# A change to a kernel

A Trainium2 kernel in raw Bass. Each change is traced through the code before it is run; then its result is given, and at the end why.

## The inputs

From the reference program:

~~~python
kernel_name = 'mk_gnn_resnorm_d4_gnn_r64_02f18a'
~~~

The reference program's inputs, by name, type and shape:

~~~text
x: float32 [100000, 64]
src: int32 [50000]
dst: int32 [50000]
edge_attr_32: float32 [50000, 32]
edge_attr_64: float32 [50000, 64]
edge_type_10: int32 [50000]
L0_gnn_W1: float32 [64, 128]
L0_gnn_b1: float32 [128]
L0_gnn_W2: float32 [128, 64]
L0_gnn_b2: float32 [64]
L1_gnn_W_out: float32 [64, 64]
L1_gnn_b_out: float32 [64]
L1_gnn_attn_w: float32 [128]
L1_gnn_res_W: float32 [64, 64]
L1_gnn_res_b: float32 [64]
L2_gnn_relation_weight: float32 [10, 64, 64]
L2_gnn_res_fc_w: float32 [64, 64]
L2_gnn_res_fc2_w: float32 [64, 64]
L3_gnn_mW1: float32 [160, 128]
L3_gnn_mb1: float32 [128]
L3_gnn_mW2: float32 [128, 64]
L3_gnn_mb2: float32 [64]
L3_gnn_uW1: float32 [128, 128]
L3_gnn_ub1: float32 [128]
L3_gnn_uW2: float32 [128, 64]
L3_gnn_ub2: float32 [64]
~~~

## The kernel

This version passes the check below. Parts that the changes do not touch are left out, as marked.

~~~python
from contextlib import ExitStack
import concourse.bass as bass
from concourse import mybir
F32 = mybir.dt.float32
BF16 = mybir.dt.bfloat16
I32 = mybir.dt.int32
ALU = mybir.AluOpType
ACT = mybir.ActivationFunctionType
AX_X = mybir.AxisListType.X
P = 128
NODES = 100000
EDGES = 50000
D = 64
# ... lines 14 to 19 left out
BLOCKS = 98
# ... lines 21 to 24 left out
TILES = 4
EDGE_BLOCK = TILES * P
# ... lines 27 to 36 left out
CHUNK = 14
AHEAD = 6
class Signal:
# ... lines 40 to 44 left out
    def part(self, n, k):
        return self.base + self.step * n + k
    def done(self, n):
        return self.part(n, self.step)
    def end_phase(self):
        self.base += self.step * self.turns
class Step:
# ... lines 52 to 55 left out
    def done(self, n):
        return self.of.part(n, self.k)
# ... lines 58 to 63 left out
    def done(self, n):
        return self.base[n % self.depth] + self.step * (n // self.depth + 1)
    def end_phase(self):
        self.base = [b + self.step * len(range(k, self.turns, self.depth)) for k, b in enumerate(self.base)]
class Signals:
    def __init__(self, ctx, nc):
        self.ctx, self.nc, self.made, self.used = ctx, nc, {}, []
        self.phase = 0
    def get(self, name, step=1, turns=BLOCKS):
        if name not in self.made:
            self.made[name] = Signal(self.ctx, self.nc, name)
        signal = self.made[name]
        signal.step, signal.turns = step, turns
        self.used.append(signal)
        return signal
# ... lines 79 to 94 left out
    def one(self):
        self.count += 1
        return self.sem, 1
# ... lines 98 to 100 left out
def over_turns(*stages):
    for turn in range(max(lag + blocks for _, lag, blocks in stages)):
        for stage, lag, blocks in stages:
            if 0 <= turn - lag < blocks:
                stage(turn - lag)
# ... lines 106 to 108 left out
def build(nc, ctx, ins, out):
    sig = Signals(ctx, nc)
    def sem(name):
        return ctx.enter_context(nc.semaphore(name))
    def sb(c, name, shape, dt=F32):
        return c.enter_context(nc.sbuf_tensor(f"{name}_{sig.phase}", shape, dt))
# ... lines 115 to 136 left out
    ident = sb(ctx, "ident", [P, P])
    ones = sb(ctx, "ones", [P, P])
# ... lines 139 to 146 left out
    b1_col = sb(ctx, "b1_col", [HID, 1])
    w2 = sb(ctx, "w2", [HID, D])
    w2_cen = sb(ctx, "w2_cen", [HID, W1])
# ... lines 150 to 163 stand in the diff
    m_w2u = sb(ctx, "m_w2u", [HID, HID])
    u_w1_2 = sb(ctx, "u_w1_2", [P, HID])
    u_w1_low = sb(ctx, "u_w1_low", [P, HID])
# ... lines 167 to 186 left out
    def row(v):
# ... lines 188 to 190 left out
    with ExitStack() as c:
# ... lines 192 to 255 left out
        small_t = pb(c, "small_t", [1, 2, BLOCKS])
        back_t = pb(c, "back_t", [BLOCKS, 2])
        made_t = [pb(c, f"made_t{k}", [P, 512]) for k in range(2)]
# ... lines 259 to 267 left out
        with nc.Block() as block:
            @block.gpsimd
            def _(pool):
# ... lines 271 to 275 left out
                nc.gpsimd.memset(ident[:, :], 0.0).then_inc(ident_set, 1)
                pool.wait_ge(ident_set, 1)
                nc.gpsimd.affine_select(out=ident[:, :], in_=ident[:, :], compare_op=ALU.not_equal, fill=1.0,
# ... lines 279 to 282 left out
            def _(dve):
# ... lines 284 to 287 left out
                vec.memset(ones[:, :], 1.0).then_inc(*v.one())
                vec.memset(ones3[:, :], 1.0).then_inc(*v.one())
                vec.memset(eps[:, :], EPS).then_inc(*v.one())
                vec.memset(cen_pair[:, :, :], 0.0).then_inc(tiles_cleared, 1)
                vec.memset(fc1_pair[:, :], 0.0).then_inc(tiles_cleared, 1)
                vec.memset(res_pair[:, :, :], 0.0).then_inc(tiles_cleared, 1)
# ... lines 294 to 303 stand in the diff
                vec.tensor_copy(edge_n[:, :], edge_ni[:, :]).then_inc(*v.one())
                vec.tensor_tensor(same[0][:, :], dst_c[:, :], prev_c[:, :], ALU.is_equal).then_inc(*v.one())
                vec.tensor_tensor(same[1][:, :], dst_c[:, :], next_c[:, :], ALU.is_equal).then_inc(*v.one())
# ... lines 307 to 334 left out
                vec.tensor_tensor_scan(carried[:, 0, 1:BLOCKS + 1], ones[0:1, 0:BLOCKS], small_t[:, 0, :], 0.0,
                                       ALU.mult, ALU.max).then_inc(*v.one())
                vec.tensor_tensor_scan(carried[:, 1, 0:BLOCKS][:, ::-1], ones[0:1, 0:BLOCKS], small_t[:, 1, :][:, ::-1],
# ... lines 338 to 414 left out
                vec.tensor_scalar(mb2_all[:, :], ones[0:D, 0:9], mb2_col[:, 0:1], None, ALU.mult).then_inc(*v.one())
# ... lines 416 to 421 left out
                vec.tensor_scalar(v1_all[:, :], ones[:, :], scores[:, 0:1], None, ALU.mult).then_inc(*v.one())
                made["v1"] = v.count
                vec.tensor_copy(score_cols[D:P, CHUNK - 1:CHUNK], scores[D:P, 1:2]).then_inc(*v.one())
                vec.tensor_copy(score_bias[:, :], scores[:, 2:3]).then_inc(*v.one())
                for half in range(2):
                    k = slice(half * D, half * D + D)
                    vec.tensor_scalar(cen2[k, 0:D], ident[k, k], -1.0 / D, None, ALU.add).then_inc(*v.one())
                    vec.tensor_tensor(res2[k, :], res2[k, :], ident[k, k], ALU.add).then_inc(*v.one())
# ... lines 430 to 449 left out
                vec.tensor_tensor(product[:, 0, :], cen2[:, 0:D], made_t[0][:, 0:D], ALU.mult).then_inc(*v.one())
                vec.tensor_tensor(product[:, 1, :], w2_cen[:, 0:D], made_t[0][:, 0:D], ALU.mult).then_inc(*v.one())
                vec.tensor_tensor(product[0:9, 2, :], cen9[:, 0, :], made_t[0][0:9, 0:D], ALU.mult).then_inc(*v.one())
# ... lines 453 to 458 left out
                settle()
                for half in range(2):
                    k = slice(half * D, half * D + D)
# ... lines 462 to 469 stand in the diff
                settle()
                for half in range(2):
                    k = slice(half * D, half * D + D)
                    vec.scalar_tensor_tensor(out=slope[k, :], in0=made_t[1][k, 0:D], scalar=SLOPE, in1=ident[k, k],
# ... lines 474 to 484 left out
                vec.tensor_copy(m_w2t[:, :], made_t[1][0:D, 128:256]).then_inc(*v.one())
                made["w2t"] = v.count
                for k in range(3):
                    vec.tensor_tensor(half9[:, k:k + 1], ident[0:9, k:k + 1], ident[0:9, k + 3:k + 4], ALU.add).then_inc(*v.one())
                vec.tensor_copy(part9_b[:, 0, :], long9[:, :]).then_inc(*v.one())
                settle()
                vec.tensor_tensor(pick9[:, :], half9[:, :], ident[0:9, 6:9], ALU.add).then_inc(*v.one())
# ... lines 492 to 516 left out
                vec.tensor_copy(m_w2u[:, :], made_t[0][:, 128:256]).then_inc(*v.one())
                settle()
            @block.sync
            def _(sp):
# ... lines 521 to 524 left out
                index_moves = [
                    (dst_c[0:FULL, :], lines(dst[0:main])), (dst_c[FULL:BLOCKS, 0:LEFT], row(dst[main:EDGES])),
                    (prev_c[0:1, 1:EDGE_BLOCK], row(dst[0:EDGE_BLOCK - 1])),
                    (prev_c[1:FULL, :], lines(dst[EDGE_BLOCK - 1:main - 1])),
                    (prev_c[FULL:BLOCKS, 0:LEFT + 1], row(dst[main - 1:EDGES])),
                    (next_c[0:FULL, :], lines(dst[1:main + 1])), (next_c[FULL:BLOCKS, 0:LEFT - 1], row(dst[main + 1:EDGES])),
                    (src_c[0:FULL, :], lines(src[0:main])), (src_c[FULL:BLOCKS, 0:LEFT], row(src[main:EDGES])),
                    (type_c[0:FULL, :], lines(types[0:main])), (type_c[FULL:BLOCKS, 0:LEFT], row(types[main:EDGES])),
# ... lines 533 to 580 left out
            def _(pe):
# ... lines 582 to 596 left out
                nc.tensor.matmul(made_t[0][:, 0:D], v1_all[0:D, :], ident[0:D, 0:D], start=True, stop=True).then_inc(tensor_steps, 1)
# ... lines 598 to 604 left out
                nc.tensor.matmul(made_t[1][0:9, 256:384], mb2_all[:, :], u_w1b[:, :], start=True, stop=True).then_inc(tensor_steps, 1)
                pe.wait_ge(vector_steps, made["w2t"])
                nc.tensor.matmul(made_t[0][:, 128:256], m_w2t[:, :], u_w1b[:, :], start=True, stop=True).then_inc(tensor_steps, 1)
# ... lines 608 to 626 left out
    class Nodes:
# ... lines 628 to 698 left out
        def turn(self, pe, n):
            pe.wait_ge(self.loaded[n], self.loaded.done(n))
            if n >= 1:
                pe.wait_ge(self.copied[n - 1], self.copied.done(n - 1))
# ... lines 703 to 705 left out
        def project(self, pe, n):
            pe.wait_ge(self.copied[n], self.copied.done(n))
# ... lines 708 to 727 left out
        def sum_up(self, pe, n):
            if self.gcn:
                pe.wait_ge(self.conv_copied[n], self.conv_copied.done(n))
            elif self.layer == "attention":
                pe.wait_ge(self.copied[n], self.copied.done(n))
# ... lines 733 to 739 left out
            def pair(q):
                return slice(q * P, (q + 1) * P)
            if self.gcn:
                for g in range(2):
                    nc.tensor.matmul(to[:, g, 0:4 * W1], ones3[:, :], b2_wide[:, :, :].rearrange("k j d -> k (j d)"),
                                     start=False, stop=False, skip_group_check=True)
                    for q in (2 * g, 2 * g + 1):
                        at = 2 * (q - 2 * g)
                        last = nc.tensor.matmul(to[:, g, at * W1:(at + 2) * W1], rows_s[:, pair(q)],
                                                cen_pair[:, :, :].rearrange("k j d -> k (j d)"), start=False, stop=True,
                                                skip_group_check=True)
            else:
# ... lines 752 to 755 left out
                for q in range(ROWS // 2):
# ... lines 757 to 766 left out
                    nc.tensor.matmul(to[:, pair(q)], rows_s[:, pair(q)], cen_pair[:, :, 0:D], start=False, stop=False,
                                     skip_group_check=True)
# ... lines 769 to 772 left out
        def copy(self, act, n):
# ... lines 774 to 776 left out
            nc.scalar.activation(self.turned_s[:, n % 4, :], self.turned_t[:, :], ACT.Copy).then_inc(self.copied[n], 1)
        def widen(self, act, n):
# ... lines 779 to 781 left out
            nc.scalar.activation(self.wide[:, n % AHEAD, :, 0:D], self.rows[:, n % AHEAD], ACT.Copy).then_inc(self.widened[n], 1)
        def bend(self, act, n):
# ... lines 784 to 836 left out
    def own_phase():
        with ExitStack() as c:
# ... lines 839 to 846 left out
            with nc.Block() as block:
# ... lines 848 to 892 left out
                def _(act):
                    def copy(n):
                        nodes.copy(act, n)
                    def bend(n):
# ... lines 897 to 937 left out
    def slot_phase():
        with ExitStack() as c:
            nodes = Nodes(c, "attention")
            placed = sem("slots_placed")
            with nc.Block() as block:
# ... lines 943 to 967 left out
                def _(act):
                    def copy(n):
# ... lines 970 to 1065 left out
    def first_conv_phase():
        with ExitStack() as c:
# ... lines 1068 to 1073 left out
            scan = sb(c, "a_scan", [P, 2, EDGE_BLOCK])
# ... lines 1075 to 1088 left out
            with nc.Block() as block:
# ... lines 1090 to 1136 left out
                def _(pe):
# ... lines 1138 to 1145 left out
                    def project(n):
# ... lines 1147 to 1151 left out
                        nc.tensor.matmul(hidden_t[:, :], w1_2[:, :], scan[:, n % 2, :], start=False, stop=True).then_inc(projected[n], 1)
# ... lines 1153 to 1168 left out
                def _(act):
                    def bend(n):
# ... lines 1171 to 1227 left out
    def second_conv_phase():
        with ExitStack() as c:
# ... lines 1230 to 1234 left out
            scan = sb(c, "b_scan", [P, 2, EDGE_BLOCK])
# ... lines 1236 to 1242 left out
            with nc.Block() as block:
# ... lines 1244 to 1280 left out
                def _(pe):
# ... lines 1282 to 1289 left out
                    def add_up(n):
# ... lines 1291 to 1295 left out
                        for t in range(TILES):
                            k = slice(t * P, (t + 1) * P)
                            nc.tensor.matmul(to[:, t, :], root[:, (n // GROUP) % 2, place_of(block_of(n))][:, k], split9[:, V_B2:V_B2 + W1], start=(t == 0), stop=False,
                                             skip_group_check=True)
                            last = nc.tensor.matmul(to[:, t, :], scan[:, n % 2, k], cen2[:, :], start=False, stop=True,
                                                    skip_group_check=True)
# ... lines 1302 to 1357 left out
    class Softmax:
# ... lines 1359 to 1385 left out
            vector, tensor, scalar = sig.get("f_vector", V_STEPS, n), sig.get("f_tensor", 5, n), sig.get("f_scalar", 4, n)
# ... lines 1387 to 1397 left out
        def row_of(self, n):
            j = n % self.chunk
            return self.chunk - 1 - j if self.back else j
# ... lines 1401 to 1421 left out
        def slide(self, columns, n):
            at = CHUNK - 1 - self.row_of(n)
            return columns[:, at:at + self.chunk]
        def load_first(self, sp):
            sp.dma_start(self.row_low_row[:, :], row(row_low[self.k])).then_inc(self.first_in[0], 16)
# ... lines 1427 to 1436 left out
        def keep(self, act, c, func, bias):
            act.wait_ge(self.scored[c], self.scored.done(c))
            if c >= 1:
                act.wait_ge(self.belows[c - 1], self.belows.done(c - 1))
            if bias is not None:
                nc.scalar.activation(self.score[:, :], self.score_t[:, :], func, bias=bias).then_inc(self.kept[c], 1)
            else:
                nc.scalar.activation(self.score[:, :], self.score_t[:, :], func).then_inc(self.kept[c], 1)
        def raise_rows(self, dve, c):
            dve.wait_ge(self.kept[c], self.kept.done(c))
# ... lines 1447 to 1462 left out
        def run_peaks(self, dve, c):
# ... lines 1464 to 1474 left out
            nc.vector.tensor_tensor_scan(self.run(self.afters_of(self.peaks, c)), self.run(self.row_low_row[:, first:first + self.chunk]),
                                         self.run(self.small_t[0:1, 0:self.chunk]), before, ALU.add, ALU.max).then_inc(self.peaks_run[c], 1)
# ... lines 1477 to 1480 left out
        def enter_peaks(self, dve, c):
            dve.wait_ge(self.peak_back[c], self.peak_back.done(c))
            nc.vector.tensor_copy(self.entry(), self.small_t[0:self.chunk, 16:17]).then_inc(self.entered[c], 1)
# ... lines 1484 to 1531 left out
        def copy_fades(self, dve, c):
            dve.wait_ge(self.sums_turned[c], self.sums_turned.done(c))
            nc.vector.tensor_copy(self.fades[:, c, :], self.small_t[0:1, 32:32 + self.chunk]).then_inc(self.fades_copied[c], 1)
        def run_totals(self, dve, c):
# ... lines 1536 to 1544 left out
            nc.vector.tensor_tensor_scan(self.run(self.afters_of(self.totals, c)), self.run(self.fades[:, c, :]),
                                         self.run(self.small_t[0:1, 48:48 + self.chunk]), before, ALU.mult, ALU.add).then_inc(self.totals_run[c], 1)
# ... lines 1547 to 1550 left out
        def enter_totals(self, dve, c):
            dve.wait_ge(self.total_back[c], self.total_back.done(c))
            nc.vector.tensor_copy(self.small[:, c % 2, 3:4], self.small_t[0:self.chunk, 64:65]).then_inc(self.total_entered[c], 1)
# ... lines 1554 to 1593 left out
        def after(self, lag, stage, eng):
            def at_chunk_end(n):
                if n % self.chunk == self.chunk - 1:
                    stage(eng, n // self.chunk)
            return at_chunk_end, lag, BLOCKS
    def attention_phase():
        X = CHUNK + 11
        RING, SCANS = X + 4, X + 4
        with ExitStack() as c:
# ... lines 1603 to 1608 left out
            scan = sb(c, "t_scan", [P, SCANS, EDGE_BLOCK])
# ... lines 1610 to 1612 left out
            score_kept, weighed = sig.get("score_kept"), sig.get("weighed")
            turned, scanned = sig.get("turned", 1, BLOCKS + X), sig.get("scanned", 1, BLOCKS + X)
            cleared = sem("t_cleared")
            with nc.Block() as block:
                @block.gpsimd
                def _(pool):
                    def gather(n):
                        if n >= RING:
                            pool.wait_ge(weighed[n - RING], weighed.done(n - RING))
                        if n >= RING:
                            pool.wait_ge(score_kept[n - RING], score_kept.done(n - RING))
# ... lines 1624 to 1632 left out
                def _(sp):
# ... lines 1634 to 1642 left out
                    def load_betas(b):
                        sp.wait_ge(soft.beta_out[b // CHUNK], soft.beta_out.done(b // CHUNK))
# ... lines 1645 to 1655 left out
                def _(pe):
# ... lines 1657 to 1667 left out
                    def match(n):
                        pe.wait_ge(scanned[n], scanned.done(n))
                        if n % CHUNK == 0:
                            if n // CHUNK - 1 >= 0:
                                pe.wait_ge(soft.kept[n // CHUNK - 1], soft.kept.done(n // CHUNK - 1))
                        nc.tensor.matmul(soft.score_t[:, :], soft.slide(score_cols, n), scan[:, n % SCANS, :],
                                         start=(n % CHUNK == 0), stop=False, skip_group_check=True)
                        if n % CHUNK == CHUNK - 1:
                            k = n // CHUNK
                            pe.wait_ge(score_kept[n], score_kept.done(n))
                            for t in range(TILES):
                                last = nc.tensor.matmul(soft.score_t[:, t * P:(t + 1) * P], source_score[:, k % 2, t, :], ident[:, :],
                                                        start=False, stop=True, skip_group_check=True)
                            last.then_inc(soft.scored[k], 1)
                    def add_up(b):
# ... lines 1683 to 1687 left out
                        nc.tensor.matmul(to[:, :, :], ones3[:, :], out_wide[:, :, :], start=True, stop=False, skip_group_check=True)
                        for t in range(TILES):
                            k = slice(t * P, (t + 1) * P)
                            nc.tensor.matmul(to[:, t, :], scan[:, n % SCANS, k], w_out_cen[:, :], start=False, stop=False,
                                             skip_group_check=True)
                            last = nc.tensor.matmul(to[:, t, :], scan[:, b % SCANS, k], res_pair[:, 1, :], start=False, stop=True,
                                                    skip_group_check=True)
                        last.then_inc(norm.summed[b], 1)
                    def turn_shares(eng, k):
                        soft.turn_shares(eng, k, weighed, (k - 1) * CHUNK - 1)
                    over_turns((turn, 1, BLOCKS + X), (add_up, X + 2, BLOCKS), (match, 2, BLOCKS),
                               soft.after(4, soft.turn_ends, pe), soft.after(5, soft.turn_peaks, pe),
                               soft.after(8, soft.turn_sums, pe), soft.after(9, soft.turn_totals, pe),
                               soft.after(11, turn_shares, pe))
                @block.scalar
                def _(act):
                    def keep_score(n):
                        act.wait_ge(gathered[n], gathered.done(n))
                        if n >= 2 * CHUNK:
                            if n // CHUNK - 2 >= 0:
                                act.wait_ge(soft.scored[n // CHUNK - 2], soft.scored.done(n // CHUNK - 2))
                        nc.scalar.activation(source_score[:, (n // CHUNK) % 2, :, n % CHUNK], got[:, n % RING, :, D],
                                             ACT.Copy).then_inc(score_kept[n], 1)
                    def keep_chunk(eng, k):
                        soft.keep(eng, k, ACT.Gelu, score_bias[0:CHUNK, 0:1])
# ... lines 1713 to 1716 left out
                    over_turns((roots, X + 3, BLOCKS), (squares, X + 2, BLOCKS), (keep_score, 1, BLOCKS),
                               soft.after(3, keep_chunk, act), soft.after(7, soft.weigh, act))
                @block.vector
                def _(dve):
                    nc.vector.memset(rows[:, :, :, :], 0.0).then_inc(cleared, 1)
                    nc.vector.memset(scan[0:D, :, :], 0.0).then_inc(cleared, 1)
                    dve.wait_ge(cleared, 2)
                    def weigh(b):
                        n = b + X
                        dve.wait_ge(soft.shares_turned[b // CHUNK], soft.shares_turned.done(b // CHUNK))
# ... lines 1727 to 1729 left out
                        nc.vector.tensor_tensor(rows[:, n % 3, :, 0:D], got[:, b % RING, :, 0:D],
                                                soft.share_t[(b // CHUNK) % 2][:, :, b % CHUNK:b % CHUNK + 1].to_broadcast([P, TILES, D]),
                                                ALU.mult).then_inc(weighed[b], 1)
                    def sum_up(n):
# ... lines 1734 to 1740 left out
                        if n >= SCANS:
                            dve.wait_ge(norm.summed[n - SCANS], norm.summed.done(n - SCANS))
# ... lines 1743 to 1745 left out
                        carry = scan[k, (n - 1) % SCANS, EDGE_BLOCK - 1:EDGE_BLOCK] if n else 0.0
                        nc.vector.tensor_tensor_scan(scan[k, n % SCANS, :], keep[k, n % 4, :], rows_t[n % 2][k, :], carry,
# ... lines 1748 to 1756 left out
                    over_turns((invert, X + 3, BLOCKS), (weigh, X, BLOCKS), (sum_up, 1, BLOCKS + X), (mask, X + 3, BLOCKS),
                               (scale, X + 3, BLOCKS), (powers, X + 2, BLOCKS),
                               soft.after(4, soft.raise_rows, dve), soft.after(5, soft.run_peaks, dve),
                               soft.after(6, soft.enter_peaks, dve), soft.after(6, soft.raise_all, dve), soft.after(6, soft.soften, dve),
                               soft.after(8, soft.sum_rows, dve), soft.after(9, soft.copy_fades, dve),
                               soft.after(9, soft.run_totals, dve), soft.after(10, soft.enter_totals, dve),
                               soft.after(10, soft.sum_all, dve), soft.after(10, soft.share_out, dve))
            sig.end_phase()
    def relation_phase():
        CH = 7
        X = CH + 8
        RING, SCANS = X + 4, X + 6
        with ExitStack() as c:
            soft = Softmax(c, CH, True, False)
# ... lines 1771 to 1774 left out
            scan = sb(c, "r_scan", [P, SCANS, EDGE_BLOCK])
            masked = sb(c, "r_masked", [P, 2, PAIRS, EDGE_BLOCK])
            half = sb(c, "r_half", [P, 3, EDGE_BLOCK], BF16)
            pick = sb(c, "r_pick", [P, 4, EDGE_BLOCK], BF16)
            feats = sb(c, "r_feats", [P, 3, TILES, 2, D])
# ... lines 1780 to 1786 stand in the diff
            rows_t = pb(c, "r_rows_t", [P, EDGE_BLOCK])
            both_t = pb(c, "r_both_t", [P, EDGE_BLOCK])
            source_t = pb(c, "r_source_t", [P, EDGE_BLOCK])
            own_t = pb(c, "r_own_t", [P, EDGE_BLOCK])
            out_t = pb(c, "r_out_t", [P, EDGE_BLOCK])
            gathered = sig.landing("gathered", TILES)
            own_in, same_in, beta_in = sig.landing("own_in"), sig.landing("same_in"), sig.landing("beta_in")
            feats_in, half_in, pick_in = sig.landing("feats_in", 4), sig.landing("half_in", 1), sig.landing("pick_in", 2)
            weighed = sig.get("weighed")
# ... lines 1796 to 1806 stand in the diff
                    def gather(n):
                        if n >= RING:
                            pool.wait_ge(weighed[n - RING], weighed.done(n - RING))
# ... lines 1810 to 1817 left out
                    over_turns((gather, 0, BLOCKS))
                @block.sync
                def _(sp):
# ... lines 1821 to 1853 left out
                    def load_betas(m):
                        sp.wait_ge(soft.beta_out[m // CH], soft.beta_out.done(m // CH))
                        sp.wait_ge(scanned[m + X - 3], scanned.done(m + X - 3))
                        sp.dma_start(keep[0:D, (m + X) % 3, :], flags_of(betas[1], block_of(m), D)).then_inc(beta_in[m], 16)
                    def load_soft(n):
                        if n % CH == 0:
                            soft.load(sp, n // CH)
                    def store(n):
                        norm.store(sp, n, of_slots(x3_table, block_of(n)))
                    over_turns((load, 0, BLOCKS), (load_feats, 0, BLOCKS), (load_soft, 1, BLOCKS), soft.after(9, soft.store_betas, sp),
# ... lines 1864 to 1866 left out
                def _(pe):
                    def turn(n):
# ... lines 1869 to 1875 left out
                        for t in range(TILES):
                            last = nc.tensor.transpose(rows_t[:, t * P:(t + 1) * P], rows[:, n % 3, t, :], ident[:, :])
                        last.then_inc(turned[n], 1)
                    def join(n):
                        pe.wait_ge(gathered[n], gathered.done(n))
                        pe.wait_ge(copied[n], copied.done(n))
                        for t in range(TILES):
                            last = nc.tensor.transpose(both_t[0:D, t * P:(t + 1) * P], got[:, n % RING, t, :], ident[:, :])
                        last.then_inc(joined[n], 1)
                    def project(n):
# ... lines 1886 to 1888 left out
                        for t in range(TILES):
                            nc.tensor.matmul(own_t[:, t * P:(t + 1) * P], feats[:, n % 3, t].rearrange("p k d -> p (k d)"), ident[:, :],
                                             start=(t == 0), stop=False, skip_group_check=True)
                        if n >= 1:
                            pe.wait_ge(picked_made[n - 1], picked_made.done(n - 1))
                        for k in range(PAIRS):
                            pe.wait_ge(masks_made[n], masks_made.part(n, k + 1))
                            nc.tensor.matmul(source_t[:, :], rel_pair[0:D, k, :], masked[0:D, n % 2, k, :], start=(k == 0),
                                             stop=(k == PAIRS - 1), skip_group_check=True)
                            last = nc.tensor.matmul(own_t[:, :], rel_pair[D:P, k, :], masked[D:P, n % 2, k, :], start=False,
                                                    stop=(k == PAIRS - 1), skip_group_check=True)
# ... lines 1900 to 1921 stand in the diff
                        if m >= 1:
                            pe.wait_ge(norm.ready[m - 1], norm.ready.done(m - 1))
                        to = norm.sum_t[0]
                        for t in range(TILES):
                            k = slice(t * P, (t + 1) * P)
                            nc.tensor.matmul(to[:, t, :], leaky[:, m % 2, k], cen2[:, 0:D], start=(t == 0), stop=False, skip_group_check=True)
                            last = nc.tensor.matmul(to[:, t, :], scan[D:P, m % SCANS, k], cen2[D:P, 0:D], start=False, stop=True,
                                                    skip_group_check=True)
                        last.then_inc(norm.summed[m], 1)
# ... lines 1931 to 1937 stand in the diff
                    def copy(n):
                        act.wait_ge(scanned[n], scanned.done(n))
                        if n >= SCANS:
                            act.wait_ge(norm.summed[n - SCANS], norm.summed.done(n - SCANS))
                        k = slice(0 if n >= X else D, P if n < BLOCKS else D)
                        nc.scalar.activation(scan[k, n % SCANS, :], both_t[k, :], ACT.Copy).then_inc(copied[n], 1)
                    def bend(n):
                        act.wait_ge(projected[n], projected.done(n))
# ... lines 1946 to 1961 stand in the diff
                            act.wait_ge(leaked[m - 1], leaked.done(m - 1))
                        nc.scalar.activation(plain[:, :], out_t[:, :], ACT.Copy).then_inc(plain_made[m], 1)
                    def squares(m):
                        norm.squares(act, m)
                    def roots(m):
# ... lines 1967 to 1973 stand in the diff
                    nc.vector.memset(rows[:, :, :, :], 0.0).then_inc(cleared, 1)
                    nc.vector.memset(feats[:, :, :, :, :], 0.0).then_inc(cleared, 1)
                    nc.vector.memset(scan[0:D, X - 1, 0:1], 0.0).then_inc(cleared, 1)
                    dve.wait_ge(cleared, 3)
                    def weigh(m):
                        n = m + X
                        dve.wait_ge(soft.shares_kept[m // CH], soft.shares_kept.done(m // CH))
# ... lines 1981 to 1983 left out
                        row = soft.row_of(m)
                        nc.vector.tensor_tensor(rows[:, n % 3, :, 0:D], got[:, m % RING, :, :],
                                                soft.own_share[:, (m // CH) % 2, :, row:row + 1].to_broadcast([P, TILES, D]),
                                                ALU.mult).then_inc(weighed[m], 1)
                    def sum_up(n):
# ... lines 1989 to 1997 left out
                        if n >= 1:
                            dve.wait_ge(copied[n - 1], copied.done(n - 1))
                        k = slice(0 if lower else D, P if upper else D)
                        carry = scan[k, (n - 1) % SCANS, 0:1] if n else 0.0
# ... lines 2002 to 2017 left out
                    def pair_up(n):
                        dve.wait_ge(bent_made[n], bent_made.done(n))
                        dve.wait_ge(picked_made[n], picked_made.done(n))
                        if n >= 2:
# ... lines 2022 to 2031 stand in the diff
                            dve.wait_ge(norm.summed[m - 2], norm.summed.done(m - 2))
                        nc.vector.scalar_tensor_tensor(out=leaky[:, m % 2, :], in0=plain[:, :], scalar=SLOPE, in1=plain[:, :],
                                                       op0=ALU.mult, op1=ALU.max).then_inc(leaked[m], 1)
# ... lines 2035 to 2042 left out
                    def keep_shares(eng, k):
                        soft.keep_shares(eng, k, weighed, (k - 1) * CH - 1)
                    over_turns((sum_up, 1, BLOCKS + X), (pick_out, 3, BLOCKS), soft.after(6, soft.run_peaks, dve), soft.after(8, soft.copy_fades, dve),
                               soft.after(8, soft.run_totals, dve), soft.after(9, keep_shares, dve), (pair_up, 3, BLOCKS), (mix, X + 2, BLOCKS),
                               (leak, X + 3, BLOCKS), (weigh, X, BLOCKS), (mask, 1, BLOCKS), (powers, X + 4, BLOCKS),
                               soft.after(5, soft.raise_rows, dve), soft.after(6, soft.enter_peaks, dve), soft.after(6, soft.raise_all, dve),
                               soft.after(6, soft.soften, dve), soft.after(7, soft.sum_rows, dve),
                               (invert, X + 4, BLOCKS), (select, X + 4, BLOCKS), (scale, X + 4, BLOCKS),
                               soft.after(8, soft.enter_totals, dve), soft.after(8, soft.sum_all, dve), soft.after(8, soft.share_out, dve))
            sig.end_phase()
    def message_phase():
        with ExitStack() as c:
# ... lines 2055 to 2071 left out
            turned, feats_turned, scanned = sig.get("turned"), sig.get("feats_turned"), sig.get("scanned")
            feats_copied, projected, bent, summed = sig.get("feats_copied"), sig.get("projected"), sig.get("bent"), sig.get("added")
            renewed, curved = sig.get("renewed"), sig.get("curved")
            zeros_set = sem("m_zeros_set")
            with nc.Block() as block:
                @block.gpsimd
                def _(pool):
# ... lines 2079 to 2093 left out
                    over_turns((gather, 0, BLOCKS), (scatter, 5, BLOCKS))
# ... lines 2095 to 2097 left out
                def _(sp):
# ... lines 2099 to 2122 left out
                    over_turns((load, 0, BLOCKS), (by_groups(load_flags), 0, BLOCKS))
                @block.tensor
                def _(pe):
                    def turn_feats(n):
# ... lines 2127 to 2129 left out
                        for t in range(TILES):
                            last = nc.tensor.transpose(feats_t[:, t * P:(t + 1) * P], feats[:, n % 4, t, :], ident[:, :])
# ... lines 2132 to 2156 left out
                    def add_up(n):
# ... lines 2158 to 2162 left out
                        for t in range(TILES):
                            k = slice(t * P, (t + 1) * P)
                            nc.tensor.matmul(to[:, t, :], hidden[:, n % 2, k], u_w2_cen[:, :], start=False, stop=False, skip_group_check=True)
                            last = nc.tensor.matmul(to[:, t, :], both[:, n % 4, k], cen_pair[:, 1, 0:D], start=False, stop=True,
                                                    skip_group_check=True)
# ... lines 2168 to 2170 left out
                def _(act):
                    def copy_feats(n):
# ... lines 2173 to 2175 left out
                        nc.scalar.activation(feats_s[:, n % 2, :], feats_t[:, :], ACT.Copy).then_inc(feats_copied[n], 1)
                    def bend(n):
# ... lines 2178 to 2247 left out
~~~

## The check

Each version is built for the chip and then run in the instruction-level simulator with its race detector on. The run must end, and the outputs must be finite and agree with the reference within bounds. A version can fail by a data race, a semaphore race, a deadlock, NaN or inf, wrong values, a read of memory that it has not written, or a refusal by the build. The simulator fills memory that was never written with NaN and refuses most reads of bytes that still belong to an earlier tile.

## Change 1, to the kernel above

~~~diff
--- before.py
+++ after.py
@@ -150,14 +150,12 @@
     w_out_cen = sb(ctx, "w_out_cen", [P, D])
     score_cols = sb(ctx, "score_cols", [P, 2 * CHUNK - 1])
     score_bias = sb(ctx, "score_bias", [P, 1])
-    ones_cols = sb(ctx, "ones_cols", [P, 2 * CHUNK - 1])
     res_pair = sb(ctx, "res_pair", [P, 2, D])
     rel_pair = sb(ctx, "rel_pair", [P, PAIRS, P])
-    fc1_2 = sb(ctx, "fc1_2", [P, D])
+    fc_both = sb(ctx, "fc_both", [P, P])
     fc1_pair = sb(ctx, "fc1_pair", [P, P])
     slope_pair = sb(ctx, "slope_pair", [P, 2, D])
     bent_pair = sb(ctx, "bent_pair", [P, 2, D])
-    fc2_2 = sb(ctx, "fc2_2", [P, D])
     m_w1 = sb(ctx, "m_w1", [P, HID])
     m_w1e = sb(ctx, "m_w1e", [DE, HID])
     m_b1 = sb(ctx, "m_b1", [HID, 1])
@@ -294,10 +292,9 @@
                 vec.memset(u_w1_low[:, :], 0.0).then_inc(tiles_cleared, 1)
                 vec.memset(w_out_cen[:, :], 0.0).then_inc(*v.one())
                 vec.memset(score_cols[:, :], 0.0).then_inc(*v.one())
-                vec.memset(ones_cols[:, :], 0.0).then_inc(*v.one())
+                vec.memset(fc_both[:, :], 0.0).then_inc(*v.one())
                 vec.memset(slot_info[:, :, :], 0.0).then_inc(*v.one())
                 settle()
-                vec.tensor_copy(ones_cols[:, CHUNK - 1:CHUNK], ones[:, 0:1]).then_inc(*v.one())
                 dve.wait_ge(numbered, 2)
                 dve.wait_ge(rows_in, 16 * ROW_LOADS)
                 vec.tensor_copy(edge_c[:, :], edge_i[:, :]).then_inc(*v.one())
@@ -462,8 +459,8 @@
                     vec.tensor_copy(cen_pair[k, half, :], cen2[k, :]).then_inc(*v.one())
                 dve.wait_ge(tensor_steps, FC_TURNED)
                 dve.wait_ge(tensor_steps, W2T_TURNED)
-                vec.tensor_copy(fc1_2[:, :], made_t[1][:, 0:D]).then_inc(*v.one())
-                vec.tensor_copy(fc2_2[:, :], made_t[1][:, D:P]).then_inc(*v.one())
+                vec.tensor_copy(fc_both[0:D, 0:D], made_t[1][0:D, 0:D]).then_inc(*v.one())
+                vec.tensor_copy(fc_both[D:P, D:P], made_t[1][D:P, D:P]).then_inc(*v.one())
                 vec.tensor_copy(fc1_pair[0:D, 0:D], made_t[1][0:D, 0:D]).then_inc(*v.one())
                 vec.tensor_copy(fc1_pair[D:P, D:P], made_t[1][D:P, 0:D]).then_inc(*v.one())
                 vec.tensor_copy(long9[:, V_MB2:V_MB2 + HID], made_t[1][0:9, 256:384]).then_inc(*v.one())
@@ -1780,7 +1777,8 @@
             picked = sb(c, "r_picked", [P, 2, EDGE_BLOCK])
             bent = sb(c, "r_bent", [P, 2, EDGE_BLOCK])
             pair = sb(c, "r_pair", [P, 2, EDGE_BLOCK])
-            moved = sb(c, "r_moved", [P, EDGE_BLOCK])
+            flipped = sb(c, "r_flipped", [P, EDGE_BLOCK])
+            columns = sb(c, "r_columns", [P, 2, TILES, CH])
             mixed = sb(c, "r_mixed", [P, 2, EDGE_BLOCK])
             plain = sb(c, "r_plain", [P, EDGE_BLOCK])
             leaky = sb(c, "r_leaky", [P, 2, EDGE_BLOCK])
@@ -1796,11 +1794,14 @@
             turned, scanned, copied = sig.get("turned", 1, BLOCKS + X), sig.get("scanned", 1, BLOCKS + X), sig.get("copied", 1, BLOCKS + X)
             joined, masks_made, projected = sig.get("joined"), sig.get("masks_made", PAIRS), sig.get("projected")
             picked_made, bent_made, paired, scored = sig.get("picked"), sig.get("bent"), sig.get("paired"), sig.get("scored")
-            sum_kept, moved_made, mixed_made, written = sig.get("sum_kept"), sig.get("moved"), sig.get("mixed"), sig.get("written")
+            own_moved, moved_made, mixed_made, written = sig.get("sum_kept"), sig.get("moved"), sig.get("mixed", 2), sig.get("written")
+            columns_kept = sig.get("score_kept", 1, soft.chunks)
             plain_made, leaked = sig.get("rising"), sig.get("leaked")
             cleared = sem("r_cleared")
             def block_of(n):
                 return BLOCKS - 1 - n
+            def columns_t(k):
+                return soft.small_t[:, 256 + 64 * (k % 2):256 + 64 * (k % 2) + TILES * CH].rearrange("p (t r) -> p t r", r=CH)
             with nc.Block() as block:
                 @block.gpsimd
                 def _(pool):
@@ -1900,22 +1901,26 @@
                         last.then_inc(projected[n], 1)
                     def match(n):
                         pe.wait_ge(paired[n], paired.done(n))
+                        k, row = n // CH, soft.row_of(n)
                         if n % CH == 0:
-                            if n // CH - 1 >= 0:
-                                pe.wait_ge(soft.kept[n // CH - 1], soft.kept.done(n // CH - 1))
-                        last = nc.tensor.matmul(soft.score_t[:, :], soft.slide(ones_cols, n), pair[:, n % 2, :],
-                                                start=(n % CH == 0), stop=(n % CH == CH - 1), skip_group_check=True)
+                            if k >= 2:
+                                pe.wait_ge(columns_kept[k - 2], columns_kept.done(k - 2))
+                        for t in range(TILES):
+                            last = nc.tensor.matmul(columns_t(k)[:, t, row:row + 1], pair[:, n % 2, t * P:(t + 1) * P], ones[:, 0:1],
+                                                    start=True, stop=True, skip_group_check=True)
                         last.then_inc(scored[n], 1)
-                        if n % CH == CH - 1:
-                            pe.wait_ge(scored[n], scored.done(n))
-                            pe.sem_inc(soft.scored[n // CH], 1)
+                    def turn_scores(eng, k):
+                        pe.wait_ge(columns_kept[k], columns_kept.done(k))
+                        if k >= 1:
+                            pe.wait_ge(soft.kept[k - 1], soft.kept.done(k - 1))
+                        for t in range(TILES):
+                            last = nc.tensor.transpose(soft.score_t[:, t * P:(t + 1) * P], columns[:, k % 2, t, :], ident[:, :])
+                        last.then_inc(soft.scored[k], 1)
                     def write(m):
-                        pe.wait_ge(sum_kept[m], sum_kept.done(m))
+                        pe.wait_ge(mixed_made[m], mixed_made.done(m))
                         if m >= 1:
                             pe.wait_ge(plain_made[m - 1], plain_made.done(m - 1))
-                        nc.tensor.matmul(out_t[0:D, :], fc1_2[:, :], scan[:, m % SCANS, :], start=True, stop=True, skip_group_check=True)
-                        pe.wait_ge(mixed_made[m], mixed_made.done(m))
-                        nc.tensor.matmul(out_t[D:P, :], fc2_2[D:P, :], mixed[D:P, m % 2, :], start=True, stop=True,
+                        nc.tensor.matmul(out_t[:, :], fc_both[:, :], mixed[:, m % 2, :], start=True, stop=True,
                                          skip_group_check=True).then_inc(written[m], 1)
                     def add_up(m):
                         pe.wait_ge(leaked[m], leaked.done(m))
@@ -1931,7 +1936,7 @@
                     def turn_shares(eng, k):
                         soft.turn_shares(eng, k, soft.total_entered, k)
                     over_turns((turn, 1, BLOCKS + X), soft.after(6, soft.turn_ends, pe), soft.after(8, soft.turn_sums, pe), soft.after(9, turn_shares, pe),
-                               (write, X + 3, BLOCKS), (match, 4, BLOCKS), (add_up, X + 4, BLOCKS), (join, 1, BLOCKS),
+                               (write, X + 3, BLOCKS), (match, 4, BLOCKS), soft.after(5, turn_scores, pe), (add_up, X + 4, BLOCKS), (join, 1, BLOCKS),
                                soft.after(6, soft.turn_peaks, pe), soft.after(8, soft.turn_totals, pe), (project, 2, BLOCKS))
                 @block.scalar
                 def _(act):
@@ -1946,16 +1951,22 @@
                         if n >= 2:
                             act.wait_ge(paired[n - 2], paired.done(n - 2))
                         nc.scalar.activation(bent[:, n % 2, :], own_t[:, :], ACT.Tanh).then_inc(bent_made[n], 1)
-                    def keep_sum(m):
-                        if m + X >= 0:
-                            act.wait_ge(copied[m + X], copied.done(m + X))
-                        nc.scalar.activation(scan[0:D, m % SCANS, :], scan[0:D, (m + X) % SCANS, :], ACT.Copy).then_inc(sum_kept[m], 1)
+                    def move_own(m):
+                        if m >= 1:
+                            act.wait_ge(mixed_made[m - 1], mixed_made.part(m - 1, 1))
+                        nc.scalar.activation(flipped[0:D, :], scan[D:P, m % SCANS, :], ACT.Copy).then_inc(own_moved[m], 1)
                     def move(m):
                         if m + X >= 0:
                             act.wait_ge(copied[m + X], copied.done(m + X))
                         if m >= 1:
                             act.wait_ge(mixed_made[m - 1], mixed_made.done(m - 1))
-                        nc.scalar.activation(moved[D:P, :], scan[0:D, (m + X) % SCANS, :], ACT.Copy).then_inc(moved_made[m], 1)
+                        nc.scalar.activation(flipped[D:P, :], scan[0:D, (m + X) % SCANS, :], ACT.Copy).then_inc(moved_made[m], 1)
+                    def keep_columns(eng, k):
+                        if k * CH + CH - 1 >= 0:
+                            act.wait_ge(scored[k * CH + CH - 1], scored.done(k * CH + CH - 1))
+                        if k >= 2:
+                            act.wait_ge(soft.scored[k - 2], soft.scored.done(k - 2))
+                        nc.scalar.activation(columns[:, k % 2], columns_t(k), ACT.Copy).then_inc(columns_kept[k], 1)
                     def take(m):
                         act.wait_ge(written[m], written.done(m))
                         if m >= 1:
@@ -1967,7 +1978,7 @@
                         norm.roots(act, m)
                     def keep_chunk(eng, k):
                         soft.keep(eng, k, ACT.Copy, None)
-                    over_turns(soft.after(5, keep_chunk, act), (copy, 1, BLOCKS + X), (bend, 3, BLOCKS), (move, X + 1, BLOCKS), (keep_sum, X + 1, BLOCKS),
+                    over_turns(soft.after(4, keep_columns, act), soft.after(5, keep_chunk, act), (copy, 1, BLOCKS + X), (bend, 3, BLOCKS), (move, X + 1, BLOCKS), (move_own, X + 1, BLOCKS),
                                (take, X + 3, BLOCKS), (squares, X + 4, BLOCKS), (roots, X + 4, BLOCKS), soft.after(7, soft.weigh, act))
                 @block.vector
                 def _(dve):
@@ -2022,10 +2033,14 @@
                             dve.wait_ge(scored[n - 2], scored.done(n - 2))
                         nc.vector.tensor_tensor(pair[:, n % 2, :], picked[:, n % 2, :], bent[:, n % 2, :], ALU.mult).then_inc(paired[n], 1)
                     def mix(m):
-                        dve.wait_ge(moved_made[m], moved_made.done(m))
+                        dve.wait_ge(own_moved[m], own_moved.done(m))
+                        if m + X >= 0:
+                            dve.wait_ge(copied[m + X], copied.done(m + X))
                         if m >= 2:
                             dve.wait_ge(written[m - 2], written.done(m - 2))
-                        nc.vector.tensor_tensor(mixed[D:P, m % 2, :], moved[D:P, :], scan[D:P, m % SCANS, :], ALU.mult).then_inc(mixed_made[m], 1)
+                        nc.vector.tensor_tensor(mixed[0:D, m % 2, :], flipped[0:D, :], scan[0:D, (m + X) % SCANS, :], ALU.add).then_inc(mixed_made[m], 1)
+                        dve.wait_ge(moved_made[m], moved_made.done(m))
+                        nc.vector.tensor_tensor(mixed[D:P, m % 2, :], flipped[D:P, :], scan[D:P, m % SCANS, :], ALU.mult).then_inc(mixed_made[m], 1)
                     def leak(m):
                         dve.wait_ge(plain_made[m], plain_made.done(m))
                         if m >= 2:
~~~

### Trace

1. Hunks in diff order.
 - Allocations: `ones_cols`, `fc1_2`, `fc2_2` go; `fc_both` [128,128] arrives.
 - Setup memset: `fc_both` is zeroed in place of `ones_cols`; the copy of the ones column goes.
 - Setup copies: two diagonal blocks of `fc_both` come from `made_t[1]`.
 - Relation allocations: `moved` becomes `flipped` [128,512]; `columns` [128,2,4,7] is added.
 - Signals: `own_moved` uses the name "sum_kept"; `mixed` gets step 2; `columns_kept` uses "score_kept" with `soft.chunks` turns. `columns_t(k)` is columns 256..283 or 320..347 of `soft.small_t` (PSUM).
 - Tensor queue: `match` writes `columns_t`; new `turn_scores` transposes into `soft.score_t`; `write` becomes one matmul.
 - Scalar queue: `keep_sum` becomes `move_own`; `keep_columns` is added at lag 4.
 - Vector queue: `mix` has two instructions.

2. `fc_both`. The memset precedes the existing `settle()`, and the copies write [0:64,0:64] and [64:128,64:128]. The old `fc1_2` was `made_t[1][:, 0:D]`, fc1 on both halves; `fc2_2[D:P]` was `made_t[1][D:P, D:P]`. The old output was fc1 applied to (sum + own) in rows 0..63 and fc2 applied to the product in rows 64..127. With `mixed[0:D]` = own + sum and `mixed[D:P]` = product, the block diagonal gives the same two halves.

3. Are the bytes of `mixed[0:D]` ready? `move_own(m)` reads `scan[D:P, m % SCANS, :]`, written by `copy(m)`. `move(m)` stands earlier in the same turn of the scalar queue and waits for `copied[m + X]`, a later count of that signal, so slot m has landed. `mix` waits for `own_moved[m]` and `copied[m + X]`, then adds. Both SBUF inputs start at partition 0; those of the product both start at 64. That satisfies the Trainium skill's VectorE rule that two SBUF inputs start in the same quadrant.

4. Reuse of `flipped`. `move_own(m)` waits for `mixed_made.part(m - 1, 1)` = base + 2(m-1) + 1, the add of m-1. `move(m)` waits for base + 2m, the product of m-1. For m=1 these are base+1 and base+2. Both increments come from the vector queue, in one order. The two halves are released separately and correctly.

5. Reuse of `scan`. Slot (m+X)%21 (X=15, SCANS=21) is rewritten by `copy(m+X+21)`, which waits for `norm.summed[m+X]`. That follows `leaked`, `written` and `mixed_made` of block m+X, so it is later than `mix(m)`. Slot m's upper half is released by `summed[m]`, after `mix(m)`. Removing `keep_sum` leaves the lower half of slot m unwritten for its sake, and `write` no longer reads it.

6. Values of the score. Old: a ones column at position `row_of(n)` put the sum over partitions into that row. New: `pair` (128×128 stationary) against `ones[:, 0:1]` gives a [128,1] column at `row`; seven blocks fill 4×7 columns. `transpose(soft.score_t[:, t*P:(t+1)*P], columns[:, k % 2, t, :], ident)` turns [128,7] into [7,128]. The shape and row order agree. `start=True` clears has_written bits across the bank, but data stays, and these columns never accumulate.

7. Waits removed from `match`: `soft.kept[k-1]` moves into `turn_scores`, where `score_t` is now overwritten. `soft.scored` is now raised by the last transpose. `columns[:, k%2]` is protected by `soft.scored[k-2]`, and same-parity PSUM columns by `columns_kept[k-2]`.

8. Deadlock? Let e be a chunk's last block. Scalar turn e+4 runs `keep_columns`, needing `scored[e]` from tensor turn e+4, which needs `paired[e]` of vector turn e+3. Tensor turn e+5 runs `turn_scores`; scalar turn e+5 runs `keep_chunk`. In turn T, `move_own` needs the add of `mix(T-X-2)` in the same vector turn; the `pair_up(T-3)` before it needs `bend(T-3)`, which precedes `move` on the scalar queue. No cycle appears in the printed order.

9. Is the bank of `small_t` free when `match` writes it? Its other readers in the printed lines are vector instructions: `run_peaks` reads `small_t[0:1, 0:chunk]`, `enter_peaks` column 16, `copy_fades` columns from 32, `run_totals` from 48, `enter_totals` column 64. The columns 256.. are disjoint bytes. The Trainium skill's PSUM page counts a TensorE write against a VectorE read in one bank and quadrant as a collision even at disjoint columns. The declaration of `small_t` is left out; bytes 0 to 1391 of one row fit a single 2 KiB bank if it starts a bank, and a tensor used by matmuls in this way plausibly does.

10. First, `keep_columns(k)` against `match(e+1)`, which writes the other parity in the same bank. `match(e+1)` waits for `paired[e+1]`, which needs `bent_made[e+1]`. In scalar turn e+4 the list runs `keep_columns` before `bend(e+1)`, and the skill calls the ScalarE queue strict FIFO. So that pair is ordered.

11. Next, `run_peaks(c)` with chunk 0, e=6. In tensor turn 12 the list starts with `turn(11)`, then `turn_ends(0)`, and later `match(8)`. `match(8)` waits only for `paired[8]`; no chunk starts there, so there is no `columns_kept` wait. `pair_up` has lag 3, so block 8 was paired in vector turn 11. `run_peaks(0)` stands in vector turn 12 and reads the output of `turn_ends(0)`. `match(8)` is queued behind `turn_ends(0)` and has no wait on `peaks_run`; `write` in between starts only at turn 18. Four [128,1] matmuls into partitions 0..127 can therefore run while `tensor_tensor_scan` reads partition 0 of that bank.

12. A middle trip, e=48: turn 54 runs `turn_ends(6)`, `write(36)`, then `match(50)`. `write(36)` waits for `mixed_made[36]`, produced by vector turn 53, before `run_peaks(6)` of turn 54. Nothing is added. The same gap appears at lag 8: `turn_sums(c)` is followed by `match(e+4)`, whose `paired[e+4]` comes from vector turn e+7, while `copy_fades` and `run_totals` of turn e+8 read the bank. For the last chunk, e=97, no block is left to match. So the gap recurs for the chunks before it.

13. `enter_peaks(c)` sits after `pair_up(e+3)` in vector turn e+6, so `match(e+3)` at tensor turn e+7 is not held by it either. Before the change `match` wrote `score_t`, so the small transposes and their vector reads formed one chain.

14. Space: globally -108 bytes per partition (`ones_cols`; `fc_both` equals the two it replaces), relation +224: small. `soft.chunks` and the width of `small_t` are in left-out lines.

15. Weighing: arithmetic, slot reuse and progress close. What remains is a tensor write into `small_t`'s bank that is unordered with vector reads of it, met first at `match(8)` against `run_peaks(0)`. The bytes do not overlap, so the failure depends on the check working by bank. The forecast is a PSUM bank conflict, with a pass as the alternative.

Verdict before the run: it fails with a data race (chance of passing: 30 in 100).

### Result

The version failed with a data race.

~~~text
PsumBankConflict: PSUM bank conflict (core 0): DVE READ(f_small_t_6) and the earlier PE WRITE(f_small_t_6) both use PSUM bank 1, partitions 0-31, and nothing orders them: the earlier instruction is PE instruction #9996 and engine DVE is only synchronized with PE instructions through #9992.
Prior Instruction I-46680 :  PE Matmult out=[dt.float32@f_small_t_6_set+346:[[512, 128], [1, 1]]] in=[dt.float32@ones_0_set:[[128, 128], [1, 1]], dt.float32@r_pair_6_set+384:[[1024, 128], [1, 128]]] start_tensor_calc=True stop_tensor_calc=True tile_size=(128, 128) tile_position=(0, 0)  update:S[scored]++1
Current Instruction I-54305 : DVE TensorScalarPtr out=[dt.float32@f_peaks_6_set+6:[[112, 1], [-1, 7]]] in=[dt.float32@f_row_low_row_6_set+97:[[98, 1], [-1, 7]], -1000000000000000000000000000000, dt.float32@f_small_t_6_set+6:[[512, 1], [-1, 7]]] op0=AluOpType.add reverse0=False op1=AluOpType.max reverse1=False apply_transpose=False is_tensor_scalar_addr=False is_scalar_tensor_tensor=True is_tensor_tensor_scan=True negate_second_output=False  update:S[f_vector]++1
~~~

## Trying a fix

Step 11 names the pair, and steps 12 and 13 its repeats. Offset 346 = 320 + 3·7 + 5 is `match(8)`, t=3, row 5, PE #9996; the read at offset 6 with `row_low_row` at 97 is `run_peaks(0)`. DVE is ordered only through PE #9992.

~~~diff
--- before.py
+++ after.py
@@ -1903,4 +1903,8 @@
                         pe.wait_ge(paired[n], paired.done(n))
                         k, row = n // CH, soft.row_of(n)
+                        if k >= 1 and n % CH == 2:
+                            pe.wait_ge(soft.entered[k - 1], soft.entered.done(k - 1))
+                        if k >= 1 and n % CH == 4:
+                            pe.wait_ge(soft.total_entered[k - 1], soft.total_entered.done(k - 1))
                         if n % CH == 0:
                             if k >= 2:
@@ -1936,6 +1940,6 @@
                     def turn_shares(eng, k):
                         soft.turn_shares(eng, k, soft.total_entered, k)
-                    over_turns((turn, 1, BLOCKS + X), soft.after(6, soft.turn_ends, pe), soft.after(8, soft.turn_sums, pe), soft.after(9, turn_shares, pe),
-                               (write, X + 3, BLOCKS), (match, 4, BLOCKS), soft.after(5, turn_scores, pe), (add_up, X + 4, BLOCKS), (join, 1, BLOCKS),
+                    over_turns((turn, 1, BLOCKS + X), (match, 4, BLOCKS), soft.after(6, soft.turn_ends, pe), soft.after(8, soft.turn_sums, pe), soft.after(9, turn_shares, pe),
+                               (write, X + 3, BLOCKS), soft.after(5, turn_scores, pe), (add_up, X + 4, BLOCKS), (join, 1, BLOCKS),
                                soft.after(6, soft.turn_peaks, pe), soft.after(8, soft.turn_totals, pe), (project, 2, BLOCKS))
                 @block.scalar
~~~

With `match` ahead of `turn_ends`, `turn_sums` and `turn_shares`, the vector reads that wait for those follow it, and stand before the `pair_up` that frees the next `match`. The two waits cover `enter_peaks` and `enter_totals`, both of the preceding vector turn, so no cycle appears. No space is added. The left-out bodies of `Softmax` may hold another access to the bank, or a wait that depended on the old order; a pass is likelier. Chance of passing: 77 in 100.

The patched version passed the check.

The pass confirms that moving `match` and adding two waits clears the reported pair and lets the run end; it was not run on a chip. It cures the fault and keeps `columns_t`, `turn_scores` and the single-matmul `write`. Its price is added order: `match` holds for `enter_peaks` and `enter_totals`, and the small transposes queue behind it. No run tested the move or either wait alone, and the waits inside `Softmax` are partly left out.

## Why change 1 failed

The rule that decides is on the Trainium skill's PSUM page: TensorE and VectorE may not touch one bank and 32-partition quadrant at once, even at disjoint columns. Before the change `match` wrote `soft.score_t`, so it put no write in the bank of `small_t`. On a chip the fault shows when the two overlap in time: the page reports `PSUM_COLLISION` and wrong data for a colliding read.

The trace in hindsight. Step 11 decided it and holds: it named the pair and the missing wait. Step 9 guessed that `small_t` fits a single bank because its declaration is left out; the printed row step of 512 float32 and "bank 1" settle that. Step 15's doubt whether the check works by bank is settled too: columns 0 to 6 and 346 do not overlap, and it still objected. The pairs at lag 8 in step 12 and at `enter_peaks` in step 13 were not reported, since the run stopped earlier; the patched version orders both and passed. Step 13's "one chain" rested partly on left-out lines.

To carry over. When a change puts matmul results into unused columns of a PSUM bank that another engine also reads or writes, check for an order between each new write and every such access to the same 32-partition quadrants, since disjoint columns do not keep them apart.
